# A change to a kernel

A Trainium2 kernel in raw Bass for eight cores. Each change is traced through the code before it is run; then its result is given, and at the end why.

## The inputs

From the reference program:

~~~python
kernel_name = 'mk_seq_preln_d1_jaxref_1024_656095'
def setup_inputs(seed: int = 0):
    np.random.seed(seed)
    _w = jnp.asarray
    def _L0_attn_setup():
        import jax, jax.numpy as jnp
        import numpy as np
        B, S, D = (4, 2048, 1024)
        KD, VD = (1024, 1024)
        key = jax.random.key(seed)
        ks = jax.random.split(key, 9)
        sc_in = 1.0 / np.sqrt(D)
        sc_v = 1.0 / np.sqrt(VD)
        return {'x': jax.random.normal(ks[0], (B, S, D), dtype=jnp.float32), 'Wq': jax.random.normal(ks[1], (KD, D), dtype=jnp.float32) * sc_in, 'bq': jax.random.normal(ks[2], (KD,), dtype=jnp.float32) * 0.01, 'Wk': jax.random.normal(ks[3], (KD, D), dtype=jnp.float32) * sc_in, 'bk': jax.random.normal(ks[4], (KD,), dtype=jnp.float32) * 0.01, 'Wv': jax.random.normal(ks[5], (VD, D), dtype=jnp.float32) * sc_in, 'bv': jax.random.normal(ks[6], (VD,), dtype=jnp.float32) * 0.01, 'Wo': jax.random.normal(ks[7], (D, VD), dtype=jnp.float32) * sc_v, 'bo': jax.random.normal(ks[8], (D,), dtype=jnp.float32) * 0.01}
    _L0_attn_in = _L0_attn_setup()
    def _L0_ffn_setup():
        import jax, jax.numpy as jnp
        import numpy as np
        DIM = 1024
        def _reference_tuple_inner(x, W_r, W_k, W_v, mu_r, mu_k):
            B, T, C = x.shape
            x_prev = jnp.concatenate([jnp.zeros((B, 1, C), x.dtype), x[:, :-1, :]], axis=1)
            xr = mu_r * x + (1.0 - mu_r) * x_prev
            xk = mu_k * x + (1.0 - mu_k) * x_prev
            r = jax.nn.sigmoid(jnp.einsum('btc,dc->btd', xr, W_r))
            k = jnp.einsum('btc,dc->btd', xk, W_k)
            k_act = jnp.square(jax.nn.relu(k))
            out = r * jnp.einsum('btc,dc->btd', k_act, W_v)
            new_state = x[:, -1, :]
            return (out, new_state)
        key = jax.random.key(seed)
        ks = jax.random.split(key, 6)
        B, T, C = (8, 2048, DIM)
        x = jax.random.normal(ks[0], (B, T, C), dtype=jnp.float32)
        s = 1.0 / np.sqrt(C)
        W_r = jax.random.uniform(ks[1], (C, C), jnp.float32, -s, s)
        W_k = jax.random.uniform(ks[2], (C, C), jnp.float32, -s, s)
        W_v = jax.random.uniform(ks[3], (C, C), jnp.float32, -s, s)
        mu_r = jax.random.uniform(ks[4], (C,), jnp.float32)
        mu_k = jax.random.uniform(ks[5], (C,), jnp.float32)
        return {'x': x, 'W_r': W_r, 'W_k': W_k, 'W_v': W_v, 'mu_r': mu_r, 'mu_k': mu_k}
    _L0_ffn_in = _L0_ffn_setup()
    _d = {
        "L0_attn_x": _L0_attn_in["x"],
        "L0_attn_Wq": _L0_attn_in["Wq"],
        "L0_attn_bq": _L0_attn_in["bq"],
        "L0_attn_Wk": _L0_attn_in["Wk"],
        "L0_attn_bk": _L0_attn_in["bk"],
        "L0_attn_Wv": _L0_attn_in["Wv"],
        "L0_attn_bv": _L0_attn_in["bv"],
        "L0_attn_Wo": _L0_attn_in["Wo"],
        "L0_attn_bo": _L0_attn_in["bo"],
        "L0_ffn_W_r": _L0_ffn_in["W_r"],
        "L0_ffn_W_k": _L0_ffn_in["W_k"],
        "L0_ffn_W_v": _L0_ffn_in["W_v"],
        "L0_ffn_mu_r": _L0_ffn_in["mu_r"],
        "L0_ffn_mu_k": _L0_ffn_in["mu_k"],
    }
    _x0 = _d["L0_attn_x"]
    _d["L0_attn_x"] = jax.random.normal(jax.random.fold_in(jax.random.key(seed), 1), (8, 4096, 1024), dtype=_x0.dtype)
    del _x0
    return _d
~~~

## The kernel

This version passes the check below. Parts that the changes do not touch are left out, as marked.

~~~python
import numpy as np
import ml_dtypes
import concourse.bass as bass
import concourse.mybir as mybir
from concourse.bass_utils import run_bass_kernel_spmd
F32 = mybir.dt.float32
BF16 = mybir.dt.bfloat16
AF = mybir.ActivationFunctionType
OP = mybir.AluOpType
D = 1024
NCH = 8
KB = 1024
def build_core(S):
    nc = bass.Bass("TRN2", target_bir_lowering=False)
    assert S % 512 == 0 and S >= 1024
    NU = S // 512
    NBLK = S // 128
    xd = nc.dram_tensor("x", [S, D], F32, kind="ExternalInput")
    wd = {w: nc.dram_tensor(w, [D, D], F32, kind="ExternalInput")
          for w in ("wq", "wk", "wv", "wot", "wk2t", "wrt", "wv2t")}
    bqf = nc.dram_tensor("bqf", [128, 8], F32, kind="ExternalInput")
    bkf = nc.dram_tensor("bkf", [128, 8], F32, kind="ExternalInput")
    bvf = nc.dram_tensor("bvf", [128, 8], F32, kind="ExternalInput")
    murf = nc.dram_tensor("murf", [128, 8], F32, kind="ExternalInput")
    mukf = nc.dram_tensor("mukf", [128, 8], F32, kind="ExternalInput")
    bobd = nc.dram_tensor("bob", [128, D], F32, kind="ExternalInput")
    idbd = nc.dram_tensor("idb", [128, 128], BF16, kind="ExternalInput")
    onbd = nc.dram_tensor("onb", [128, 128], BF16, kind="ExternalInput")
    idfd = nc.dram_tensor("idf", [128, 128], F32, kind="ExternalInput")
    maskd = nc.dram_tensor("mask", [128, 128], F32, kind="ExternalInput")
    epsd = nc.dram_tensor("epsc", [128, 1], F32, kind="ExternalInput")
    yd = nc.dram_tensor("y", [S, D], F32, kind="ExternalOutput")
    kd = nc.dram_tensor("kd", [NU, 128, 8192], BF16, kind="Internal")
    td = nc.dram_tensor("td", [NU, 128, 8192], BF16, kind="Internal")
    vd = nc.dram_tensor("vd", [NBLK, 128, 2048], BF16, kind="Internal")
    wcd = nc.dram_tensor("wcd", [3, 128, 16384], BF16, kind="Internal")
    x1d = nc.dram_tensor("x1d", [NBLK, 128, D], F32, kind="Internal")
    xr3 = xd.ap().rearrange("(n p) m -> n p m", p=128)
    yr3 = yd.ap().rearrange("(n p) m -> n p m", p=128)
    ps = nc.alloc_psum_tensor("ps", [128, 4096], F32)
    def bank(i):
        return ps.ap()[:, (i % 8) * 512:(i % 8 + 1) * 512]
    def bank_pair(i):
        return ps.ap()[:, i * 512:(i + 2) * 512]
    def const(name, shape, dtype=F32):
        return nc.alloc_sbuf_tensor(name, shape, dtype)
    c_idb = const("c_idb", [128, 128], BF16)
# ... lines 48 to 76 left out
    def at(name, kb, shape, dtype=F32):
        per = int(np.prod(shape[1:])) * mybir.dt.size(dtype)
        off = base + int(kb * KB)
        assert off + per <= top, (name, off + per - top)
        return nc.alloc_sbuf_tensor_at(name, shape, dtype, offset=off)
# ... lines 82 to 109 left out
    T = [at("T0", 160, [128, 8192], BF16), at("T1", 32, [128, 8192], BF16)]
    K = [at("K0", 176, [128, 8192], BF16), at("K1", 80, [128, 8192], BF16)]
    V = [at("V0", 64, [128, 8192], BF16), at("V1", 48, [128, 8192], BF16)]
    o_sb = at("o_sb", 96, [128, 4096])
    a_sb = [at(f"a_sb{i}", 112 + 2 * i, [128, 512]) for i in range(2)]
    p_sb = [at(f"p_sb{i}", 116 + 2 * i, [128, 512]) for i in range(2)]
    phl = [at(f"phl{i}", 120 + 2 * i, [128, 1024], BF16) for i in range(2)]
    pT = [at(f"pT{i}", 124 + 2 * i, [128, 1024], BF16) for i in range(2)]
    js = at("js", 128, [128, 512])
    xb = [at(f"xb{i}", 130 + 4 * i, [128, 1024]) for i in range(2)]
    f_w = [at("wk2", 0, [128, 16384], BF16), at("wr", 32, [128, 16384], BF16),
           at("wv2", 80, [128, 16384], BF16)]
    y2T = at("y2T", 64, [128, 513])
# ... lines 123 to 133 left out
    sem = nc.alloc_semaphore
# ... lines 135 to 143 left out
    pe_g = sem("pe_g")
# ... lines 145 to 150 left out
    st_k = [sem("st_k0"), sem("st_k1")]
    st_t = sem("st_t")
    st_v = [sem("st_v0"), sem("st_v1")]
# ... lines 154 to 156 left out
    wc_st = [sem("wc_st0"), sem("wc_st1")]
    t_ld = [sem("t_ld0"), sem("t_ld1")]
    k_ld = [sem("k_ld0"), sem("k_ld1")]
    v_ld = [sem("v_ld0"), sem("v_ld1")]
    xb_ld = [sem("xb_ld0"), sem("xb_ld1")]
    pe_qk = sem("pe_qk")
    ac_abs = sem("ac_abs")
    dv_st = sem("dv_st")
    ac_p = sem("ac_p")
    ac_hi = sem("ac_hi")
    gp_lo = sem("gp_lo")
    pe_t = sem("pe_t")
    dv_pt = sem("dv_pt")
    pe_pv = sem("pe_pv")
    dv_o = sem("dv_o")
    dv_x1 = sem("dv_x1")
    gp_x1 = sem("gp_x1")
    x1_st = [sem(f"x1_st{i}") for i in range(4)]
    fw_ld = [sem(f"fw_ld{i}") for i in range(3)]
    xin_ld = sem("xin_ld")
    f_mv = sem("f_mv")
    f_sq = sem("f_sq")
    f_y = sem("f_y")
# ... lines 180 to 199 left out
    def g_m(i):
        if i < 4:
            return 16 + i
        if i < 8:
            return 21 + i
        return 29 + 2 * (i - 8)
    def g_u(u):
        return 45 + 24 * u
    def g_t(u, mo):
        return g_u(u) + (2 * mo if u + 1 < NU else mo)
    def g_x(u, c):
        return 30 + 2 * c if u == 0 else g_u(u - 1) + 2 * c + 1
    def g_v(u, i):
        return g_u(u) + (16 if u + 1 < NU else 8) + i
    G_ALL = g_v(NU - 1, 7) + 1
    def hi_of(g):
        return g + 1 if g < 20 else g - 4
    items = []
# ... lines 218 to 221 left out
    NI = len(items)
    chunks = [(g, j) for g in range(NU) for j in range(g + 1)]
    NCK = len(chunks)
    epi = [i for i, it in enumerate(items) if it[0] == it[1]]
    epi_no = {i: n for n, i in enumerate(epi)}
    epi_blk = [items[i][0] * 4 + items[i][2] for i in epi]
    def group_end(g):
        return 2 * (g + 1) * (g + 2)
    def c_u(u):
        return 8 + 32 * u
    def c_x(u, c):
        return 7 if u == 0 else c_u(u - 1) + 16 + 2 * c
    def c_v(u, i):
        return c_u(u) + (17 + 2 * i if u + 1 < NU else 16 + i)
    def w24(t, k, c0, n):
        return t.ap()[:, k * 1024 + c0:k * 1024 + c0 + n]
    def hl(t, k, off, c0, n):
        return t.ap()[:, k * 512 + off + c0:k * 512 + off + c0 + n]
    def fw(t, k, off, c0, n):
        return t.ap()[:, k * 2048 + off + c0:k * 2048 + off + c0 + n]
    W_NAMES = ("wq", "wk", "wv", "wot")
    F_NAMES = ("wk2t", "wrt", "wv2t")
    def rows(name, k):
        return wd[name].ap().rearrange("(c p) m -> c p m", p=128)[k]
    def sync_prog(e):
# ... lines 247 to 249 left out
        for dst, src in ((c_idb, idbd), (c_onb, onbd), (c_idf, idfd),
                         (c_mask, maskd), (c_mur, murf), (c_muk, mukf),
                         (c_eps, epsd), (bob, bobd)):
            e.dma_start(out=dst.ap(), in_=src.ap()).then_inc(c_ld, 16)
        for p in range(16, 32):
            if p >= 20:
# ... lines 256 to 261 left out
        def load_x(u):
            if u >= 2:
                e.wait_ge(pe_g, g_x(u - 2, 7) + 1)
            for b in range(4):
                e.dma_start(out=xa[u % 2].ap()[:, b * 1024:(b + 1) * 1024],
                            in_=xr3[u * 4 + b]).then_inc(x_ld[u % 2], 16)
        e.wait_ge(pe_g, 16)
        load_x(0)
        load_x(1)
        def store_k(u):
            e.wait_ge(ps_free, g_x(u, 7) + 1)
            e.dma_start(out=kd.ap()[u], in_=yT[u % 2].ap()
                        ).then_inc(st_k[u % 2], 16)
        def load_t(g):
            e.wait_ge(st_t, 16 * (g + 1))
            if g >= 2:
                e.wait_ge(pe_qk, group_end(g - 2))
            e.dma_start(out=T[g % 2].ap(), in_=td.ap()[g]
                        ).then_inc(t_ld[g % 2], 16)
        def load_k(n):
            j = chunks[n][1]
            e.wait_ge(st_k[j % 2], 16 * (j // 2 + 1))
            if n >= 2:
                e.wait_ge(pe_qk, chunk_end(n - 2))
            e.dma_start(out=K[n % 2].ap(), in_=kd.ap()[j]
                        ).then_inc(k_ld[n % 2], 16)
        def load_v(n):
            j = chunks[n][1]
            e.wait_ge(st_v[0], 32 * (j + 1))
            e.wait_ge(st_v[1], 32 * (j + 1))
            if n >= 2:
                e.wait_ge(pe_pv, chunk_end(n - 2))
            e.dma_start(out=bass.AP(V[n % 2], 0,
                                    [[8192, 128], [2048, 4], [1, 2048]]),
                        in_=bass.AP(vd, j * 4 * 128 * 2048,
                                    [[2048, 128], [128 * 2048, 4], [1, 2048]])
                        ).then_inc(v_ld[n % 2], 16)
        def chunk_end(n):
            return 4 * (n + 1)
        def store_x1(t):
            s = epi_blk[t] % 4
            e.wait_ge(gp_x1, t + 1)
            e.dma_start(out=x1d.ap()[epi_blk[t]],
                        in_=o_sb.ap()[:, s * 1024:(s + 1) * 1024]
                        ).then_inc(x1_st[s], 16)
            if t + 2 < NBLK:
                e.dma_start(out=xb[t % 2].ap(), in_=xr3[epi_blk[t + 2]]
                            ).then_inc(xb_ld[t % 2], 16)
        store_k(0)
        load_x(2) if NU > 2 else None
        for u in range(NU):
            if u == NU - 1:
                load_t(0)
                e.wait_ge(pe_g, g_v(NU - 2, 7) + 1)
                load_k(0)
                load_v(0)
            e.wait_ge(ps_free, g_t(u, 7) + 1)
            e.dma_start(out=td.ap()[u], in_=tS.ap()).then_inc(st_t, 16)
            if u + 1 < NU:
                store_k(u + 1)
                if u + 3 < NU:
                    load_x(u + 3)
            for b in range(4):
                e.wait_ge(ps_free, g_v(u, 2 * b + 1) + 1)
                e.dma_start(out=vd.ap()[4 * u + b], in_=vS[b % 2].ap()
                            ).then_inc(st_v[b % 2], 16)
        e.wait_ge(pe_g, G_ALL)
        load_k(1)
        load_v(1)
        load_t(1)
        e.wait_ge(st_v[0], 32 * NU)
        e.wait_ge(st_v[1], 32 * NU)
        e.wait_ge(wc_st[0], 16 * 12)
        e.wait_ge(wc_st[1], 16 * 12)
        for n in range(2):
            e.dma_start(out=xb[n].ap(), in_=xr3[epi_blk[n]]
                        ).then_inc(xb_ld[n], 16)
        for w in range(1):
            e.dma_start(out=f_w[w].ap(), in_=wcd.ap()[w]
                        ).then_inc(fw_ld[w], 16)
        for n in range(NCK):
            g, j = chunks[n]
            if n + 2 < NCK:
                load_k(n + 2)
            if j == g:
                if g + 2 < NU:
                    load_t(g + 2)
                store_x1(4 * g)
                store_x1(4 * g + 1)
            if n + 2 < NCK:
                load_v(n + 2)
            if j == g:
                store_x1(4 * g + 2)
                store_x1(4 * g + 3)
            if n == NCK - 4:
                load_xin(e, 0)
        e.dma_start(out=f_w[1].ap(), in_=wcd.ap()[1]).then_inc(fw_ld[1], 16)
        e.dma_start(out=f_w[2].ap(), in_=wcd.ap()[2]).then_inc(fw_ld[2], 16)
        for i in range(4):
            e.wait_ge(x1_st[i], 16 * NU)
        load_x1r(e, 0)
        load_x1r(e, 1)
        if NU > 1:
            load_xin(e, 1)
        for u in range(NU):
# ... lines 367 to 373 left out
            if u + 2 < NU:
                load_xin(e, u + 2)
        e.wait_ge(y_st[0], 16 * (NBLK // 2))
        e.wait_ge(y_st[1], 16 * (NBLK // 2))
    def load_xin(e, u):
        if u == 0:
            for i in range(4):
                e.wait_ge(x1_st[i], 16)
        else:
            e.wait_ge(pe_x2, 8 * u)
        for b in range(4):
            e.dma_start(out=xin[b].ap(), in_=x1d.ap()[4 * u + b]
                        ).then_inc(xin_ld, 16)
    def load_x1r(e, t):
        if t >= 2:
            e.wait_ge(y_st[t % 2], 16 * (t // 2))
        e.dma_start(out=x1r[t % 2].ap(), in_=x1d.ap()[t]
                    ).then_inc(x1r_ld[t % 2], 16)
    def tensor_prog(e):
# ... lines 393 to 409 left out
        def product(g, lh, ll, rh, rl, m, h):
            e.wait_ge(ps_free, g - 7)
            for k in range(NCH):
                e.matmul(bank(g), w24(lh, k, m * 128, 128),
                         w24(rh, k, h * 512, 512), start=(k == 0), stop=False)
                e.matmul(bank(g), w24(lh, k, m * 128, 128),
                         w24(rl, k, h * 512, 512), start=False, stop=False)
                mm = e.matmul(bank(g), w24(ll, k, m * 128, 128),
                              w24(rh, k, h * 512, 512), start=False,
                              stop=(k == NCH - 1))
            mm.then_inc(pe_g, 1)
        for g in range(8, 16):
            product(g, w_hi[0], w_lo[0], w_hi[1], w_lo[1], g // 2, g % 2)
        def transposes(u, c):
            g = g_x(u, c)
            e.wait_ge(ln_y, u + 1)
            e.wait_ge(ps_free, g - 7)
            for b in range(4):
                mm = e.transpose(bank(g)[:, b * 128:(b + 1) * 128],
                                 xa[u % 2].ap()[:, b * 1024 + c * 128:
                                                b * 1024 + (c + 1) * 128],
                                 c_idf.ap())
            mm.then_inc(pe_g, 1)
# ... lines 433 to 463 left out
        for u in range(NU):
# ... lines 465 to 481 left out
            for i in range(8):
# ... lines 483 to 485 left out
                for k in range(NCH):
# ... lines 487 to 492 left out
                    mm = e.matmul(bank(g), hl(y, k, 4096, b * 128, 128),
                                  w24(m_hi, k, h * 512, 512), start=False,
                                  stop=(k == NCH - 1))
                mm.then_inc(pe_g, 1)
        e.wait_ge(ps_free, G_ALL)
        def scores(i):
            g, j, s, n = items[i]
            ck = i // 4
            e.wait_ge(t_ld[g % 2], 16 * (g // 2 + 1))
            e.wait_ge(k_ld[ck % 2], 16 * (ck // 2 + 1))
            if i >= 2:
                e.wait_ge(ac_abs, i - 1)
            out = bank(i % 2)[:, 0:n]
            t, kk = T[g % 2], K[ck % 2]
            for k in range(NCH):
                th = t.ap()[:, s * 1024 + k * 128:s * 1024 + (k + 1) * 128]
                tl = t.ap()[:, 4096 + s * 1024 + k * 128:
                            4096 + s * 1024 + (k + 1) * 128]
                e.matmul(out, th, hl(kk, k, 0, 0, n), start=(k == 0),
                         stop=False)
                e.matmul(out, th, hl(kk, k, 4096, 0, n), start=False,
                         stop=False)
                mm = e.matmul(out, tl, hl(kk, k, 0, 0, n), start=False,
                              stop=(k == NCH - 1))
            mm.then_inc(pe_qk, 1)
        def weights_t(i):
            n = items[i][3]
            e.wait_ge(ac_hi, i + 1)
            if i >= 2:
                e.wait_ge(dv_pt, i - 1)
            o = bank(2 + i % 2).bitcast(BF16)
            for kb in range(n // 128):
                e.transpose(o[:, kb * 128:(kb + 1) * 128],
                            phl[i % 2].ap()[:, kb * 128:(kb + 1) * 128],
                            c_idb.ap())
            e.wait_ge(gp_lo, i + 1)
            for kb in range(n // 128):
                mm = e.transpose(
                    o[:, 512 + kb * 128:512 + (kb + 1) * 128],
                    phl[i % 2].ap()[:, 512 + kb * 128:512 + (kb + 1) * 128],
                    c_idb.ap())
            mm.then_inc(pe_t, 1)
        def values(i):
            n = items[i][3]
            ck = i // 4
            e.wait_ge(dv_pt, i + 1)
            e.wait_ge(v_ld[ck % 2], 16 * (ck // 2 + 1))
            if i >= 2:
                e.wait_ge(dv_o, i - 1)
            v, w = V[ck % 2], pT[i % 2]
            for kb in range(n // 128):
                ph = w.ap()[:, kb * 128:(kb + 1) * 128]
                pl = w.ap()[:, 512 + kb * 128:512 + (kb + 1) * 128]
                last = kb == n // 128 - 1
                for h in range(2):
                    o = bank(4 + 2 * (i % 2) + h)
                    vh = fw(v, kb, 0, h * 512, 512)
                    vl = fw(v, kb, 1024, h * 512, 512)
                    e.matmul(o, ph, vh, start=(kb == 0), stop=False)
                    e.matmul(o, ph, vl, start=False, stop=False)
                    mm = e.matmul(o, pl, vh, start=False, stop=last)
            mm.then_inc(pe_pv, 1)
        def bank_ready(g):
            p = g - 8
# ... lines 557 to 559 left out
                e.wait_ge(dv_x2, 8)
                return
            if p < 8:
                if p < 1:
                    e.wait_ge(ac_abs, NI)
                elif p < 3:
                    e.wait_ge(dv_pt, NI)
                else:
                    e.wait_ge(dv_o, NI - 1 if p < 5 else NI)
                return
            u, n = (p - 8) // 32, (p - 8) % 32
# ... lines 571 to 580 left out
        def transposes2(u, c):
            g = c_x(u, c)
            if c == 0 or u > 0:
                e.wait_ge(f_y, u + 1)
            if u > 0:
                bank_ready(g)
            elif c == 0:
                e.wait_ge(ac_abs, NI - 1)
            else:
                e.wait_ge(dv_x2, c)
            for b in range(4):
                mm = e.transpose(bank(g + 1)[:, b * 128:(b + 1) * 128],
                                 xin[b].ap()[:, c * 128:(c + 1) * 128],
                                 c_idf.ap())
            mm.then_inc(pe_x2, 1)
        def keys(u, mo, k):
            o = bank(c_u(u) + mo + 1)
            wh = fw(f_w[0], k, 0, mo * 128, 128)
            wl = fw(f_w[0], k, 1024, mo * 128, 128)
            e.matmul(o, wh, hl(xk, k, 0, 0, 512), start=(k == 0), stop=False)
            e.matmul(o, wh, hl(xk, k, 4096, 0, 512), start=False, stop=False)
            mm = e.matmul(o, wl, hl(xk, k, 0, 0, 512), start=False,
                          stop=(k == NCH - 1))
            if k == NCH - 1:
                mm.then_inc(pe_k, 1)
        for i in range(NI + 2):
            if i < NI:
                scores(i)
            if i == NI - 1:
                transposes2(0, 0)
            if 1 <= i <= NI:
                weights_t(i - 1)
            if i == NI:
                transposes2(0, 1)
            if i >= 2:
                values(i - 2)
        for u in range(NU):
            if u == 0:
                e.wait_ge(fw_ld[0], 16)
                for k in range(NCH):
                    e.wait_ge(ac_kh, k + 1)
# ... lines 622 to 639 left out
            def by_token(g, x, w, i, done):
                b, h = i // 2, i % 2
                for k in range(NCH):
                    th = hl(x, k, 0, b * 128, 128)
                    tl = hl(x, k, 4096, b * 128, 128)
                    wh = fw(w, k, 0, h * 512, 512)
                    wl = fw(w, k, 1024, h * 512, 512)
                    e.matmul(bank(g + 1), th, wh, start=(k == 0), stop=False)
                    e.matmul(bank(g + 1), th, wl, start=False, stop=False)
                    mm = e.matmul(bank(g + 1), tl, wh, start=False,
                                  stop=(k == NCH - 1))
                mm.then_inc(done, 1)
# ... lines 652 to 667 left out
    def vector_prog(e):
# ... lines 669 to 711 left out
        def split(acc, h, l):
            e.tensor_copy(h, acc)
            e.drain()
            e.tensor_tensor(l, acc, h, op=OP.subtract).then_inc(w_spl, 1)
        def lo_of(g, out, hi):
            e.wait_ge(hi_g, hi_of(g))
            e.tensor_tensor(out, bank(g), hi, op=OP.subtract
                            ).then_inc(ps_free, 1)
        def a_evict(g):
            m, h = g // 2, g % 2
            lo_of(g, w24(a_lo, m, h * 512, 512), w24(a_hi, m, h * 512, 512))
# ... lines 723 to 747 left out
        def m_evict(i):
            lo_of(g_m(i), w24(m_lo, i // 2, (i % 2) * 512, 512),
                  w24(m_hi, i // 2, (i % 2) * 512, 512))
        def ln_stats(u, b):
            if b == 0:
                e.wait_ge(x_ld[u % 2], 64 * (u // 2 + 1))
            for h in range(2):
                e.bn_stats(s_bn.ap()[:, (b * 2 + h) * 6:(b * 2 + h + 1) * 6],
                           xa[u % 2].ap()[:, b * 1024 + h * 512:
                                          b * 1024 + (h + 1) * 512])
        def ln_aggr(u):
            e.drain()
            for b in range(4):
                e.bn_aggr(s_mv.ap()[:, b * 2:(b + 1) * 2],
                          s_bn.ap()[:, b * 12:(b + 1) * 12]
                          ).then_inc(ln_mv, 1)
# ... lines 764 to 781 left out
        def x_evict(u, c):
            y = yT[u % 2]
            lo_of(g_x(u, c), hl(y, c, 4096, 0, 512), hl(y, c, 0, 0, 512))
# ... lines 785 to 818 left out
        for u in range(NU):
            for mo in range(NCH):
                g = g_t(u, mo)
                e.wait_ge(hi_g, hi_of(g))
                e.scalar_tensor_tensor(
                    tile4(tS, 4096 + mo * 128), bank4(g),
                    c_ce.ap()[:, mo:mo + 1], tile4(tS, mo * 128),
                    op0=OP.add, op1=OP.subtract).then_inc(ps_free, 1)
                if u + 1 < NU:
                    x_evict(u + 1, mo)
# ... lines 829 to 832 left out
            for b in range(4):
# ... lines 834 to 838 left out
                if u + 2 < NU:
                    ln_norm(u + 2, b)
        e.wait_ge(st_t, 16 * NU)
        e.wait_ge(st_v[0], 32 * NU)
        e.wait_ge(st_v[1], 32 * NU)
        e.wait_ge(wc_st[0], 16 * 12)
        e.wait_ge(wc_st[1], 16 * 12)
        e.wait_ge(st_k[(NU - 1) % 2], 16 * ((NU - 1) // 2 + 1))
        phase = [0] * 4
        def weights_out(i):
            n = items[i][3]
            e.wait_ge(pe_t, i + 1)
            if i >= 2:
                e.wait_ge(pe_pv, i - 1)
            src = bank(2 + i % 2).bitcast(BF16)
            if n == 512:
                e.tensor_copy(pT[i % 2].ap(), src).then_inc(dv_pt, 1)
            else:
                e.tensor_copy(
                    bass.AP(pT[i % 2], 0, [[1024, 128], [512, 2], [1, n]]),
                    src.rearrange("p (h n) -> p h n", h=2)[:, :, 0:n]
                ).then_inc(dv_pt, 1)
        def maximum(i):
            g, j, s, n = items[i]
            a = a_sb[i % 2].ap()
            e.wait_ge(ac_abs, i + 1)
            if j == g:
                e.tensor_tensor(a[:, n - 128:n], a[:, n - 128:n], c_mask.ap(),
                                op=OP.add)
                e.drain()
            if j == 0:
                phase[s] = 0
                start = 0.0
            else:
                start = s_nm.ap()[:, 2 * s + phase[s]:2 * s + phase[s] + 1]
                phase[s] = 1 - phase[s]
            if i >= 2:
                e.wait_ge(ac_p, i - 1)
            new = s_nm.ap()[:, 2 * s + phase[s]:2 * s + phase[s] + 1]
            e.tensor_scalar(js.ap()[:, 0:n], a[:, 0:n], -1.0, start,
                            op0=OP.mult, op1=OP.min, accum_out=new
                            ).then_inc(dv_st, 1)
# ... lines 881 to 932 left out
                                   ).then_inc(dv_mr, 1)
        e.memset(s_car.ap(), 0.0)
        for i in range(NI + 2):
            if 1 <= i <= NI:
                weights_out(i - 1)
            if i < NI:
                maximum(i)
            if i == NI - 1:
# ... lines 941 to 951 left out
        for u in range(NU):
            for mo in range(NCH):
                e.wait_ge(ac_sq, 8 * u + mo + 1)
                if u == 0 and mo == 0:
                    e.wait_ge(gp_x1, NBLK)
                e.tensor_copy(hl(k2, mo, 0, 0, 512), tsq[mo % 2].ap()
                              ).then_inc(dv_k2, 1)
                if u + 1 < NU and mo == 3:
                    e.wait_ge(xin_ld, 64 * (u + 2))
                    ln2_stats(e, wait=False)
            if u + 1 < NU:
                ln2_norm(e, u + 1)
# ... lines 964 to 970 left out
                                ).then_inc(dv_v, 1)
    def ln2_stats(e, wait=True):
        if wait:
            e.wait_ge(xin_ld, 64)
        for b in range(4):
            for h in range(2):
                e.bn_stats(s_bn.ap()[:, (b * 2 + h) * 6:(b * 2 + h + 1) * 6],
                           xin[b].ap()[:, h * 512:(h + 1) * 512])
        e.drain()
        for b in range(4):
            e.bn_aggr(s_mv.ap()[:, b * 2:(b + 1) * 2],
                      s_bn.ap()[:, b * 12:(b + 1) * 12]).then_inc(f_mv, 1)
    def ln2_norm(e, u):
        e.wait_ge(f_sq, u + 1)
        e.reciprocal(s_rinv.ap(), s_rst.ap())
        e.drain()
        for b in range(4):
            mm = e.tensor_scalar(xin[b].ap(), xin[b].ap(),
                                 s_mv.ap()[:, b * 2:b * 2 + 1],
                                 s_rinv.ap()[:, b:b + 1], op0=OP.subtract,
                                 op1=OP.mult)
        mm.then_inc(f_y, 1)
    def tile4(t, off):
        return bass.AP(t, off, [[8192, 128], [1024, 4], [1, 128]])
    def bank4(g):
        return bank(g).rearrange("p (b n) -> p b n", b=4)
    def scalar_prog(e):
        for dst, src in ((c_bk, bkf), (c_bq, bqf), (c_bv, bvf)):
            e.dma_start(out=dst.ap(), in_=src.ap()).then_inc(c_b, 16)
        def piece(p):
            kk, side = p // 2, p % 2
            if p < 16:
                e.wait_ge(q_ld[p], 16)
            else:
                e.wait_ge(w_ld[p % 4], 16 * (p // 4 - 3))
            if p == 16:
                e.wait_ge(w_acc, 8)
                e.wait_ge(w_lg, 8)
            e.copy(w24(w_hi[2 * (kk // 8) + side], kk % 8, 0, 1024),
                   (stq[p] if p < 16 else stg[p % 4]).ap()).then_inc(w_h, 1)
        def hi_out(g, out):
            e.wait_ge(pe_g, g + 1)
            e.copy(out, bank(g)).then_inc(hi_g, 1)
# ... lines 1014 to 1024 left out
        def sqrt_ln(u):
            e.wait_ge(ln_mv, 4 * (u + 1))
            if u > 0:
                e.wait_ge(ln_y, u)
            e.activation(s_rst.ap(), bass.AP(s_mv, 1, [[8, 128], [2, 4]]),
                         AF.Sqrt, bias=c_eps.ap()).then_inc(ln_sq, 1)
        def m_out(i):
            hi_out(g_m(i), w24(m_hi, i // 2, (i % 2) * 512, 512))
        def x_out(u, c):
            if c == 0 and u == 0:
                e.wait_ge(ps_free, 25)
            if c == 0 and u >= 2:
                e.wait_ge(st_k[u % 2], 16 * (u // 2))
            hi_out(g_x(u, c), hl(yT[u % 2], c, 0, 0, 512))
# ... lines 1039 to 1049 left out
        for u in range(NU):
            for mo in range(NCH):
                g = g_t(u, mo)
                if mo == 0 and u > 0:
                    e.wait_ge(st_t, 16 * u)
                if mo == 0 and u == 0:
                    e.wait_ge(ps_free, 25)
                e.wait_ge(pe_g, g + 1)
                e.activation(tile4(tS, mo * 128), bank4(g), AF.Identity,
                             bias=c_ce.ap()[:, mo:mo + 1]).then_inc(hi_g, 1)
                if u + 1 < NU:
                    x_out(u + 1, mo)
            if u + 2 < NU:
                sqrt_ln(u + 2)
            for i in range(8):
                b, h = i // 2, i % 2
                if h == 0 and 4 * u + b >= 2:
                    e.wait_ge(st_v[b % 2], 16 * ((4 * u + b) // 2))
                hi_out(g_v(u, i), vS[b % 2].ap()[:, h * 512:(h + 1) * 512])
        e.wait_ge(st_t, 16 * NU)
        e.wait_ge(st_v[0], 32 * NU)
        e.wait_ge(st_v[1], 32 * NU)
        phase = [0] * 4
        for i in range(NI):
            g, j, s, n = items[i]
            q = i % 2
            a = a_sb[q].ap()[:, 0:n]
            e.wait_ge(pe_qk, i + 1)
            blk = 4 * g + s
            e.activation(a, bank(i % 2)[:, 0:n], AF.Abs, scale=1.0 / 32,
                         bias=s_r.ap()[:, blk:blk + 1]).then_inc(ac_abs, 1)
            e.wait_ge(dv_st, i + 1)
            if i >= 2:
                e.wait_ge(gp_lo, i - 1)
                e.wait_ge(pe_t, i - 1)
            if i >= 4:
                e.wait_ge(dv_o, i - 3)
            if j == 0:
# ... lines 1088 to 1095 left out
            e.activation(p_sb[q].ap()[:, 0:n], a, AF.Exp, bias=new,
                         accum_out=s_lp.ap()[:, i % 4:i % 4 + 1]
                         ).then_inc(ac_p, 1)
            e.activation(phl[q].ap()[:, 0:n], a, AF.Exp, bias=new
                         ).then_inc(ac_hi, 1)
            if i == NI - 7:
                sqrt_ln2(e, 0)
        def mix_hi(u, c):
            n = 8 * u + c
            e.wait_ge(dv_mk, n + 1)
            e.copy(hl(xk, c, 0, 0, 512), xkf.ap()).then_inc(ac_kh, 1)
            e.wait_ge(dv_mr, n + 1)
            e.copy(hl(xr, c, 0, 0, 512), xrf.ap()).then_inc(ac_rh, 1)
        for c in range(NCH):
            mix_hi(0, c)
        for i in range(4):
            e.wait_ge(x1_st[i], 16 * NU)
        for u in range(NU):
            for mo in range(NCH):
# ... lines 1115 to 1136 left out
    def sqrt_ln2(e, u):
        e.wait_ge(f_mv, 4 * (u + 1))
        if u > 0:
            e.wait_ge(f_y, u)
        e.activation(s_rst.ap(), bass.AP(s_mv, 1, [[8, 128], [2, 4]]),
                     AF.Sqrt, bias=c_eps.ap()).then_inc(f_sq, 1)
    def gpsimd_prog(e):
# ... lines 1144 to 1152 left out
        def load_w(n):
            if n >= 2:
                e.wait_ge(wc_l, n - 1)
            e.dma_start(out=wst[n % 2].ap(), in_=rows(F_NAMES[n // 8], n % 8)
                        ).then_inc(wc_ld[n % 2], 16)
        load_w(0)
        for n in range(24):
# ... lines 1160 to 1162 left out
            if n >= 2:
                e.wait_ge(wc_st[n % 2], 16 * (n // 2))
            h, l = whl[n % 2].ap()[:, 0:1024], whl[n % 2].ap()[:, 1024:2048]
            e.tensor_copy(h, wst[n % 2].ap()).then_inc(wc_h, 1)
# ... lines 1167 to 1170 left out
            e.dma_start(out=wcd.ap()[n // 8][:, (n % 8) * 2048:
                                             (n % 8 + 1) * 2048],
                        in_=whl[n % 2].ap()).then_inc(wc_st[n % 2], 16)
        e.wait_ge(st_t, 16 * NU)
        def finish(t):
            s = epi_blk[t] % 4
            o = o_sb.ap()[:, s * 1024:(s + 1) * 1024]
            e.wait_ge(dv_x1, t + 1)
            e.tensor_tensor(o, o, c_bp.ap(), op=OP.add).then_inc(gp_x1, 1)
        for i in range(NI):
            n = items[i][3]
            q = i % 2
            e.wait_ge(ac_hi, i + 1)
            if i >= 2:
                e.wait_ge(pe_t, i - 1)
            e.tensor_tensor(phl[q].ap()[:, 512:512 + n], p_sb[q].ap()[:, 0:n],
                            phl[q].ap()[:, 0:n], op=OP.subtract
                            ).then_inc(gp_lo, 1)
            if i - 2 in epi_no:
                finish(epi_no[i - 2])
        def mix_lo(u, c):
            n = 8 * u + c
            e.wait_ge(ac_kh, n + 1)
            e.tensor_tensor(hl(xk, c, 4096, 0, 512), xkf.ap(),
                            hl(xk, c, 0, 0, 512), op=OP.subtract
                            ).then_inc(gp_kl, 1)
            e.wait_ge(ac_rh, n + 1)
            e.tensor_tensor(hl(xr, c, 4096, 0, 512), xrf.ap(),
                            hl(xr, c, 0, 0, 512), op=OP.subtract
                            ).then_inc(gp_rl, 1)
# ... lines 1201 to 1226 left out
        def _(eng):
            sync_prog(eng)
        @block.tensor
        def _(eng):
            tensor_prog(eng)
        @block.vector
        def _(eng):
            vector_prog(eng)
        @block.scalar
        def _(eng):
            scalar_prog(eng)
        @block.gpsimd
        def _(eng):
            gpsimd_prog(eng)
# ... lines 1241 to 1243 left out
    def mat(name):
        return np.ascontiguousarray(np.asarray(inputs[name], f32))
    def mat_t(name):
        return np.ascontiguousarray(np.asarray(inputs[name], f32).T)
    def fm(name):
        return np.ascontiguousarray(
            np.asarray(inputs[name], f32).reshape(8, 128).T)
# ... lines 1251 to 1275 left out
    Bsz, S, _ = x.shape
# ... lines 1277 to 1288 left out
~~~

## The check

Each version is built for the chip and then run in the instruction-level simulator with its race detector on. The run must end, and the outputs must be finite and agree with the reference within bounds. A version can fail by a data race, a semaphore race, a deadlock, NaN or inf, wrong values, a read of memory that it has not written, or a refusal by the build. The simulator fills memory that was never written with NaN and refuses most reads of bytes that still belong to an earlier tile.

## Change 1, to the kernel above

~~~diff
--- before.py
+++ after.py
@@ -113,10 +113,10 @@
     o_sb = at("o_sb", 96, [128, 4096])
     a_sb = [at(f"a_sb{i}", 112 + 2 * i, [128, 512]) for i in range(2)]
     p_sb = [at(f"p_sb{i}", 116 + 2 * i, [128, 512]) for i in range(2)]
-    phl = [at(f"phl{i}", 120 + 2 * i, [128, 1024], BF16) for i in range(2)]
-    pT = [at(f"pT{i}", 124 + 2 * i, [128, 1024], BF16) for i in range(2)]
-    js = at("js", 128, [128, 512])
-    xb = [at(f"xb{i}", 130 + 4 * i, [128, 1024]) for i in range(2)]
+    phl = [at(f"phl{i}", 120 + 2 * i, [128, 1024], BF16) for i in range(3)]
+    pT = [at(f"pT{i}", 126 + 2 * i, [128, 1024], BF16) for i in range(3)]
+    js = at("js", 132, [128, 512])
+    xb = [at(f"xb{i}", 134 + 4 * i, [128, 1024]) for i in range(2)]
     f_w = [at("wk2", 0, [128, 16384], BF16), at("wr", 32, [128, 16384], BF16),
            at("wv2", 80, [128, 16384], BF16)]
     y2T = at("y2T", 64, [128, 513])
@@ -165,14 +165,14 @@
     ac_p = sem("ac_p")
     ac_hi = sem("ac_hi")
     gp_lo = sem("gp_lo")
-    pe_t = sem("pe_t")
-    dv_pt = sem("dv_pt")
+    t_dn = [sem(f"t_dn{i}") for i in range(3)]
     pe_pv = sem("pe_pv")
     dv_o = sem("dv_o")
     dv_x1 = sem("dv_x1")
     gp_x1 = sem("gp_x1")
     x1_st = [sem(f"x1_st{i}") for i in range(4)]
     fw_ld = [sem(f"fw_ld{i}") for i in range(3)]
+    xin_ld0 = sem("xin_ld0")
     xin_ld = sem("xin_ld")
     f_mv = sem("f_mv")
     f_sq = sem("f_sq")
@@ -227,6 +227,30 @@
     epi_blk = [items[i][0] * 4 + items[i][2] for i in epi]
     def group_end(g):
         return 2 * (g + 1) * (g + 2)
+    def chunk_end(n):
+        return 4 * (n + 1)
+    def load_t(e, g):
+        e.wait_ge(st_t, 16 * (g + 1))
+        if g >= 2:
+            e.wait_ge(pe_qk, group_end(g - 2))
+        e.dma_start(out=T[g % 2].ap(), in_=td.ap()[g]).then_inc(t_ld[g % 2], 16)
+    def load_k(e, n):
+        j = chunks[n][1]
+        e.wait_ge(st_k[j % 2], 16 * (j // 2 + 1))
+        if n >= 2:
+            e.wait_ge(pe_qk, chunk_end(n - 2))
+        e.dma_start(out=K[n % 2].ap(), in_=kd.ap()[j]).then_inc(k_ld[n % 2], 16)
+    def load_v(e, n):
+        j = chunks[n][1]
+        e.wait_ge(st_v[0], 32 * (j + 1))
+        e.wait_ge(st_v[1], 32 * (j + 1))
+        if n >= 2:
+            e.wait_ge(pe_pv, chunk_end(n - 2))
+        e.dma_start(out=bass.AP(V[n % 2], 0,
+                                [[8192, 128], [2048, 4], [1, 2048]]),
+                    in_=bass.AP(vd, j * 4 * 128 * 2048,
+                                [[2048, 128], [128 * 2048, 4], [1, 2048]])
+                    ).then_inc(v_ld[n % 2], 16)
     def c_u(u):
         return 8 + 32 * u
     def c_x(u, c):
@@ -272,49 +296,14 @@
             e.wait_ge(ps_free, g_x(u, 7) + 1)
             e.dma_start(out=kd.ap()[u], in_=yT[u % 2].ap()
                         ).then_inc(st_k[u % 2], 16)
-        def load_t(g):
-            e.wait_ge(st_t, 16 * (g + 1))
-            if g >= 2:
-                e.wait_ge(pe_qk, group_end(g - 2))
-            e.dma_start(out=T[g % 2].ap(), in_=td.ap()[g]
-                        ).then_inc(t_ld[g % 2], 16)
-        def load_k(n):
-            j = chunks[n][1]
-            e.wait_ge(st_k[j % 2], 16 * (j // 2 + 1))
-            if n >= 2:
-                e.wait_ge(pe_qk, chunk_end(n - 2))
-            e.dma_start(out=K[n % 2].ap(), in_=kd.ap()[j]
-                        ).then_inc(k_ld[n % 2], 16)
-        def load_v(n):
-            j = chunks[n][1]
-            e.wait_ge(st_v[0], 32 * (j + 1))
-            e.wait_ge(st_v[1], 32 * (j + 1))
-            if n >= 2:
-                e.wait_ge(pe_pv, chunk_end(n - 2))
-            e.dma_start(out=bass.AP(V[n % 2], 0,
-                                    [[8192, 128], [2048, 4], [1, 2048]]),
-                        in_=bass.AP(vd, j * 4 * 128 * 2048,
-                                    [[2048, 128], [128 * 2048, 4], [1, 2048]])
-                        ).then_inc(v_ld[n % 2], 16)
-        def chunk_end(n):
-            return 4 * (n + 1)
-        def store_x1(t):
-            s = epi_blk[t] % 4
-            e.wait_ge(gp_x1, t + 1)
-            e.dma_start(out=x1d.ap()[epi_blk[t]],
-                        in_=o_sb.ap()[:, s * 1024:(s + 1) * 1024]
-                        ).then_inc(x1_st[s], 16)
-            if t + 2 < NBLK:
-                e.dma_start(out=xb[t % 2].ap(), in_=xr3[epi_blk[t + 2]]
-                            ).then_inc(xb_ld[t % 2], 16)
         store_k(0)
         load_x(2) if NU > 2 else None
         for u in range(NU):
             if u == NU - 1:
-                load_t(0)
+                load_t(e, 0)
                 e.wait_ge(pe_g, g_v(NU - 2, 7) + 1)
-                load_k(0)
-                load_v(0)
+                load_k(e, 0)
+                load_v(e, 0)
             e.wait_ge(ps_free, g_t(u, 7) + 1)
             e.dma_start(out=td.ap()[u], in_=tS.ap()).then_inc(st_t, 16)
             if u + 1 < NU:
@@ -325,36 +314,16 @@
                 e.wait_ge(ps_free, g_v(u, 2 * b + 1) + 1)
                 e.dma_start(out=vd.ap()[4 * u + b], in_=vS[b % 2].ap()
                             ).then_inc(st_v[b % 2], 16)
-        e.wait_ge(pe_g, G_ALL)
-        load_k(1)
-        load_v(1)
-        load_t(1)
-        e.wait_ge(st_v[0], 32 * NU)
-        e.wait_ge(st_v[1], 32 * NU)
-        e.wait_ge(wc_st[0], 16 * 12)
-        e.wait_ge(wc_st[1], 16 * 12)
-        for n in range(2):
-            e.dma_start(out=xb[n].ap(), in_=xr3[epi_blk[n]]
-                        ).then_inc(xb_ld[n], 16)
-        for w in range(1):
-            e.dma_start(out=f_w[w].ap(), in_=wcd.ap()[w]
-                        ).then_inc(fw_ld[w], 16)
-        for n in range(NCK):
-            g, j = chunks[n]
-            if n + 2 < NCK:
-                load_k(n + 2)
-            if j == g:
-                if g + 2 < NU:
-                    load_t(g + 2)
-                store_x1(4 * g)
-                store_x1(4 * g + 1)
-            if n + 2 < NCK:
-                load_v(n + 2)
-            if j == g:
-                store_x1(4 * g + 2)
-                store_x1(4 * g + 3)
-            if n == NCK - 4:
-                load_xin(e, 0)
+        for i in range(NI):
+            n = items[i][3]
+            e.wait_ge(ac_hi, i + 1)
+            e.wait_ge(gp_lo, i + 1)
+            if i >= 3:
+                e.wait_ge(pe_pv, i - 2)
+            e.dma_start_transpose(
+                out=pT[i % 3].ap()[:, 0:2 * n].rearrange("p (b q) -> p b q",
+                                                         q=128),
+                in_=phl[i % 3].ap()[:, 0:2 * n]).then_inc(t_dn[i % 3], 16)
         e.dma_start(out=f_w[1].ap(), in_=wcd.ap()[1]).then_inc(fw_ld[1], 16)
         e.dma_start(out=f_w[2].ap(), in_=wcd.ap()[2]).then_inc(fw_ld[2], 16)
         for i in range(4):
@@ -383,7 +352,7 @@
             e.wait_ge(pe_x2, 8 * u)
         for b in range(4):
             e.dma_start(out=xin[b].ap(), in_=x1d.ap()[4 * u + b]
-                        ).then_inc(xin_ld, 16)
+                        ).then_inc(xin_ld0 if u == 0 else xin_ld, 16)
     def load_x1r(e, t):
         if t >= 2:
             e.wait_ge(y_st[t % 2], 16 * (t // 2))
@@ -500,9 +469,9 @@
             ck = i // 4
             e.wait_ge(t_ld[g % 2], 16 * (g // 2 + 1))
             e.wait_ge(k_ld[ck % 2], 16 * (ck // 2 + 1))
-            if i >= 2:
-                e.wait_ge(ac_abs, i - 1)
-            out = bank(i % 2)[:, 0:n]
+            if i >= 4:
+                e.wait_ge(ac_abs, i - 3)
+            out = bank(i % 4)[:, 0:n]
             t, kk = T[g % 2], K[ck % 2]
             for k in range(NCH):
                 th = t.ap()[:, s * 1024 + k * 128:s * 1024 + (k + 1) * 128]
@@ -515,34 +484,17 @@
                 mm = e.matmul(out, tl, hl(kk, k, 0, 0, n), start=False,
                               stop=(k == NCH - 1))
             mm.then_inc(pe_qk, 1)
-        def weights_t(i):
-            n = items[i][3]
-            e.wait_ge(ac_hi, i + 1)
-            if i >= 2:
-                e.wait_ge(dv_pt, i - 1)
-            o = bank(2 + i % 2).bitcast(BF16)
-            for kb in range(n // 128):
-                e.transpose(o[:, kb * 128:(kb + 1) * 128],
-                            phl[i % 2].ap()[:, kb * 128:(kb + 1) * 128],
-                            c_idb.ap())
-            e.wait_ge(gp_lo, i + 1)
-            for kb in range(n // 128):
-                mm = e.transpose(
-                    o[:, 512 + kb * 128:512 + (kb + 1) * 128],
-                    phl[i % 2].ap()[:, 512 + kb * 128:512 + (kb + 1) * 128],
-                    c_idb.ap())
-            mm.then_inc(pe_t, 1)
         def values(i):
             n = items[i][3]
             ck = i // 4
-            e.wait_ge(dv_pt, i + 1)
+            e.wait_ge(t_dn[i % 3], 16 * (i // 3 + 1))
             e.wait_ge(v_ld[ck % 2], 16 * (ck // 2 + 1))
             if i >= 2:
                 e.wait_ge(dv_o, i - 1)
-            v, w = V[ck % 2], pT[i % 2]
+            v, w = V[ck % 2], pT[i % 3]
             for kb in range(n // 128):
                 ph = w.ap()[:, kb * 128:(kb + 1) * 128]
-                pl = w.ap()[:, 512 + kb * 128:512 + (kb + 1) * 128]
+                pl = w.ap()[:, n + kb * 128:n + (kb + 1) * 128]
                 last = kb == n // 128 - 1
                 for h in range(2):
                     o = bank(4 + 2 * (i % 2) + h)
@@ -560,10 +512,8 @@
                 e.wait_ge(dv_x2, 8)
                 return
             if p < 8:
-                if p < 1:
+                if p < 3:
                     e.wait_ge(ac_abs, NI)
-                elif p < 3:
-                    e.wait_ge(dv_pt, NI)
                 else:
                     e.wait_ge(dv_o, NI - 1 if p < 5 else NI)
                 return
@@ -608,8 +558,6 @@
                 scores(i)
             if i == NI - 1:
                 transposes2(0, 0)
-            if 1 <= i <= NI:
-                weights_t(i - 1)
             if i == NI:
                 transposes2(0, 1)
             if i >= 2:
@@ -845,19 +793,6 @@
         e.wait_ge(wc_st[1], 16 * 12)
         e.wait_ge(st_k[(NU - 1) % 2], 16 * ((NU - 1) // 2 + 1))
         phase = [0] * 4
-        def weights_out(i):
-            n = items[i][3]
-            e.wait_ge(pe_t, i + 1)
-            if i >= 2:
-                e.wait_ge(pe_pv, i - 1)
-            src = bank(2 + i % 2).bitcast(BF16)
-            if n == 512:
-                e.tensor_copy(pT[i % 2].ap(), src).then_inc(dv_pt, 1)
-            else:
-                e.tensor_copy(
-                    bass.AP(pT[i % 2], 0, [[1024, 128], [512, 2], [1, n]]),
-                    src.rearrange("p (h n) -> p h n", h=2)[:, :, 0:n]
-                ).then_inc(dv_pt, 1)
         def maximum(i):
             g, j, s, n = items[i]
             a = a_sb[i % 2].ap()
@@ -933,8 +868,6 @@
                                    ).then_inc(dv_mr, 1)
         e.memset(s_car.ap(), 0.0)
         for i in range(NI + 2):
-            if 1 <= i <= NI:
-                weights_out(i - 1)
             if i < NI:
                 maximum(i)
             if i == NI - 1:
@@ -957,7 +890,7 @@
                 e.tensor_copy(hl(k2, mo, 0, 0, 512), tsq[mo % 2].ap()
                               ).then_inc(dv_k2, 1)
                 if u + 1 < NU and mo == 3:
-                    e.wait_ge(xin_ld, 64 * (u + 2))
+                    e.wait_ge(xin_ld, 64 * (u + 1))
                     ln2_stats(e, wait=False)
             if u + 1 < NU:
                 ln2_norm(e, u + 1)
@@ -971,7 +904,7 @@
                                 ).then_inc(dv_v, 1)
     def ln2_stats(e, wait=True):
         if wait:
-            e.wait_ge(xin_ld, 64)
+            e.wait_ge(xin_ld0, 64)
         for b in range(4):
             for h in range(2):
                 e.bn_stats(s_bn.ap()[:, (b * 2 + h) * 6:(b * 2 + h + 1) * 6],
@@ -1066,9 +999,13 @@
                 if h == 0 and 4 * u + b >= 2:
                     e.wait_ge(st_v[b % 2], 16 * ((4 * u + b) // 2))
                 hi_out(g_v(u, i), vS[b % 2].ap()[:, h * 512:(h + 1) * 512])
+        e.wait_ge(pe_g, G_ALL)
         e.wait_ge(st_t, 16 * NU)
         e.wait_ge(st_v[0], 32 * NU)
         e.wait_ge(st_v[1], 32 * NU)
+        load_k(e, 1)
+        load_v(e, 1)
+        load_t(e, 1)
         phase = [0] * 4
         for i in range(NI):
             g, j, s, n = items[i]
@@ -1076,12 +1013,13 @@
             a = a_sb[q].ap()[:, 0:n]
             e.wait_ge(pe_qk, i + 1)
             blk = 4 * g + s
-            e.activation(a, bank(i % 2)[:, 0:n], AF.Abs, scale=1.0 / 32,
+            e.activation(a, bank(i % 4)[:, 0:n], AF.Abs, scale=1.0 / 32,
                          bias=s_r.ap()[:, blk:blk + 1]).then_inc(ac_abs, 1)
             e.wait_ge(dv_st, i + 1)
             if i >= 2:
                 e.wait_ge(gp_lo, i - 1)
-                e.wait_ge(pe_t, i - 1)
+            if i >= 3:
+                e.wait_ge(t_dn[i % 3], 16 * (i // 3))
             if i >= 4:
                 e.wait_ge(dv_o, i - 3)
             if j == 0:
@@ -1096,8 +1034,16 @@
             e.activation(p_sb[q].ap()[:, 0:n], a, AF.Exp, bias=new,
                          accum_out=s_lp.ap()[:, i % 4:i % 4 + 1]
                          ).then_inc(ac_p, 1)
-            e.activation(phl[q].ap()[:, 0:n], a, AF.Exp, bias=new
+            e.activation(phl[i % 3].ap()[:, 0:n], a, AF.Exp, bias=new
                          ).then_inc(ac_hi, 1)
+            ck = i // 4
+            if i % 4 == 0 and 1 <= ck < NCK - 1:
+                load_k(e, ck + 1)
+                if chunks[ck - 1][0] == chunks[ck - 1][1] and \
+                        chunks[ck - 1][0] + 2 < NU:
+                    load_t(e, chunks[ck - 1][0] + 2)
+            if i % 4 == 2 and 1 <= ck < NCK - 1:
+                load_v(e, ck + 1)
             if i == NI - 7:
                 sqrt_ln2(e, 0)
         def mix_hi(u, c):
@@ -1172,22 +1118,38 @@
                                              (n % 8 + 1) * 2048],
                         in_=whl[n % 2].ap()).then_inc(wc_st[n % 2], 16)
         e.wait_ge(st_t, 16 * NU)
+        e.wait_ge(st_v[0], 32 * NU)
+        e.wait_ge(st_v[1], 32 * NU)
+        e.wait_ge(wc_st[0], 16 * 12)
+        e.wait_ge(wc_st[1], 16 * 12)
+        for n in range(2):
+            e.dma_start(out=xb[n].ap(), in_=xr3[epi_blk[n]]
+                        ).then_inc(xb_ld[n], 16)
         def finish(t):
             s = epi_blk[t] % 4
             o = o_sb.ap()[:, s * 1024:(s + 1) * 1024]
             e.wait_ge(dv_x1, t + 1)
             e.tensor_tensor(o, o, c_bp.ap(), op=OP.add).then_inc(gp_x1, 1)
+            e.wait_ge(gp_x1, t + 1)
+            e.dma_start(out=x1d.ap()[epi_blk[t]], in_=o
+                        ).then_inc(x1_st[s], 16)
+            if t + 2 < NBLK:
+                e.dma_start(out=xb[t % 2].ap(), in_=xr3[epi_blk[t + 2]]
+                            ).then_inc(xb_ld[t % 2], 16)
         for i in range(NI):
             n = items[i][3]
             q = i % 2
             e.wait_ge(ac_hi, i + 1)
-            if i >= 2:
-                e.wait_ge(pe_t, i - 1)
-            e.tensor_tensor(phl[q].ap()[:, 512:512 + n], p_sb[q].ap()[:, 0:n],
-                            phl[q].ap()[:, 0:n], op=OP.subtract
+            e.tensor_tensor(phl[i % 3].ap()[:, n:2 * n], p_sb[q].ap()[:, 0:n],
+                            phl[i % 3].ap()[:, 0:n], op=OP.subtract
                             ).then_inc(gp_lo, 1)
             if i - 2 in epi_no:
                 finish(epi_no[i - 2])
+            if i == 6:
+                e.dma_start(out=f_w[0].ap(), in_=wcd.ap()[0]
+                            ).then_inc(fw_ld[0], 16)
+            if i == NI - 13:
+                load_xin(e, 0)
         def mix_lo(u, c):
             n = 8 * u + c
             e.wait_ge(ac_kh, n + 1)
~~~

### Trace

1. The diff in order.
   - Layout: `phl` and `pT` get three slots each (120–126, 126–132), `js` moves to 132 and `xb` to 134–142.
   - Semaphores: `pe_t` and `dv_pt` give way to `t_dn[3]`; `xin_ld0` is new.
   - `load_t`, `load_k`, `load_v` and `chunk_end` are hoisted, and the three loads take an engine.
   - `sync_prog`: the chunk loop with `store_x1`, the loads and `load_xin(e, 0)` goes; a loop of `dma_start_transpose` from `phl` to `pT` comes.
   - `tensor_prog`: scores go to `bank(i % 4)`, `weights_t` goes, `values` reads `pT[i % 3]`, and `bank_ready` changes.
   - `vector_prog`: `weights_out` goes and the `xin_ld` counts change.
   - `scalar_prog`: waits on `t_dn`, and K, V and T loads are issued.
   - `gpsimd_prog`: `xb` loads, x1 stores, `f_w[0]` and `load_xin(e, 0)`.

2. Sizes. x is (8, 4096, 1024), so S = 4096 per core, NU = 8, NBLK = 32, NCK = 36 and NI = `group_end(7)` = 2·8·9 = 144. A `phl` or `pT` slot is 1024·2 = 2 KiB, so 120..126 and 126..132 abut without overlap, `js` is 132..134, and `xb` is 134..142. T0 starts at 160. The offsets of `xin` and the other FFN buffers lie in left-out lines, so a clash in 138..142 cannot be judged.

3. Transposed layout. For n = 512 the source is `phl[:, 0:1024]`, eight 128-column blocks; for n = 128 it is two. Gpsimd writes the low half at `n:2 * n`, and `values` reads `pl` at `n + kb * 128`. Output block b is the transpose of source block b, so high and low land where they are read. The dtype is BF16, the issuer is SP and the destination is SBUF; the Trainium skill's DMA page names these three among its terms for a DMA transpose. All transposes share the SP stream, so the page's warning about two transposing streams does not apply.

4. Slot reuse in `phl` and `pT`. ACT at i = 3 waits `t_dn[0] >= 16`, the transpose of item 0. At i = 70 it waits `t_dn[1] >= 368`, and item 67 is the 23rd in that slot: 23·16 = 368. At i = 143 it waits `t_dn[2] >= 752`, 47·16, item 140. Sync before item i waits `pe_pv >= i - 2`, so `values(i - 3)` has finished with that `pT` slot. Gpsimd's low write follows `ac_hi`, which carries ACT's wait. The three-slot rotation is ordered.

5. Score banks. `scores(i)` waits `ac_abs >= i - 3`, so Abs of item i-4 has read `bank(i % 4)`. `transposes2(0, 0)` uses bank 8 mod 8 = 0, last used by item 140; its wait `ac_abs >= 143` covers that. `bank_ready` for p = 0, 1, 2 concerns banks 1, 2, 3 (items 141, 142, 143) and waits `ac_abs >= 144`. Banks 4 to 7 keep `dv_o`. No bank conflict follows.

6. Could ACT block on its own loads? At i = 4, `load_k(e, 2)` waits `pe_qk >= 4`, already met by `pe_qk >= 5`. `load_t(e, 2)` wants `group_end(0)` = 4. At i = 6, `load_v(e, 2)` waits `pe_pv >= 4`; `values(3)` is issued in PE iteration 5, ahead of `scores(6)`, whose `pe_qk` of 7 ACT has seen. At ck = 34, i = 136, chunk 35 is loaded. Every wait is behind work already ordered, so no cycle.

7. Mixed issuers. `t_ld[0]` rises from sync for group 0 and from ACT for group 2. The second is issued after `pe_qk >= 4`, which follows PE's wait on the first 16, so these increments are ordered. `xin_ld0` carries the first 64; vector's `64 * (u + 1)` then counts loads 1 to u+1 on `xin_ld`.

8. Gpsimd's early loads. `xb` waits for `st_t`, all `st_v` and both `wc_st`; the last `vd` stores follow `ps_free` of G_ALL, so projections are over. `f_w[0]` at i == 6 comes after the `wc_st` waits and `ac_hi >= 7`. The final two `finish` calls (items 142, 143) are in left-out lines.

9. Waits removed with the sync loop. The old loop ended with `store_x1(4 * g + 3)` at t = 31, holding sync at `e.wait_ge(gp_x1, t + 1)` = 32: every item accumulated and finished. The next printed lines are unchanged: `e.dma_start(out=f_w[1].ap(), in_=wcd.ap()[1])` and the same for `f_w[2]`. What now holds them? The last trip, i = 143, waits `ac_hi >= 144`, `gp_lo >= 144` and `pe_pv >= 141`, then only issues the transpose. The `x1_st` waits come after both loads.

10. Bytes under `f_w[1]`. `at("wr", 32, [128, 16384], BF16)` is 32 KiB: 32..64. V1 is `at("V1", 48, [128, 8192], BF16)`: 48..64. Chunk 35 holds items 140..143 and 35 % 2 = 1, so `values(140)` to `values(143)` read V1. `pe_pv >= 141` covers item 140 only. Item 143 cannot have run at all: it waits `t_dn[2] >= 16 * 48`, which the transpose issued just before raises on completion. Could queue order rescue it? Both DMAs are on sync, but the reader is PE, after the transpose completes; nothing delays the load for it. The write to V1 and those reads are unordered on every schedule.

11. Bytes under `f_w[2]`. `at("wv2", 80, ...)` covers 80..112; `o_sb` is 96..112. Vector's accumulation of the last items, gpsimd's `tensor_tensor(o, o, ...)` and the x1 stores, now on gpsimd, still use `o_sb`, and sync waits on none of `dv_o`, `gp_x1` or `x1_st` beforehand. A second unordered overlap. T1 and K1 are safe, since `ac_hi >= 144` implies all scores are done.

12. Weighing. The layout, transposes, banks and load order close. The loss of the `gp_x1` wait does not: the weight loads onto V1 and `o_sb` are not ordered after the last items, irrespective of timing. Wrong values could result too, but the race detector should report the unordered access first. The forecast is a data race.

Verdict before the run: it fails with a data race (chance of passing: 4 in 100).

### Result

The version failed with a data race.

~~~text
RaceCondition: Single-core race (core 0)
WRITE(wr_119) without proper synchronization with prior op READ(V1_103) which is PE instruction #10727, but this WRITE is only synchronized with PE instructions through #10692. The current op is SDMA packets on HWDGE queue of SP (qSPDynamicHW) engines 0,1,2,3,4,5,6,7,8,9,10,11,12,13,14,15 (#267 on engine 0).
Prior Instruction I-13066 :  PE Matmult out=[dt.float32@ps_set+2048:[[4096, 128], [1, 512]]] in=[dt.bfloat16@V1_103_set:[[8192, 128], [1, 512]], dt.bfloat16@pT1_113_set+256:[[1024, 128], [1, 128]]] start_tensor_calc=False stop_tensor_calc=False tile_size=(128, 128) tile_position=(0, 0) 
Current Instruction I-932 :  SP DMACopy out=[dt.bfloat16@wr_119_set:[[16384, 128], [1, 16384]]] in=[dt.bfloat16@wcd_set+2097152:[[16384, 128], [1, 16384]]] queue=qSPDynamicHW mode=Copy oob_is_err=True cce_op=AluOpType.bypass single_packet=False ant_dge_precooked=True  update:S[fw_ld1]+=16
~~~

## Trying a fix

Steps 9 and 10 found the reported fault: the SP write to `wr` meets a PE read of `V1`, #10727, while its waits reach PE only through #10692. `pT1` and PSUM offset 2048 fit item 142. Step 11's `o_sb` overlap needs its own wait, after the Pool-issued stores.

~~~diff
--- before.py
+++ after.py
@@ -325,8 +325,9 @@
                                                          q=128),
                 in_=phl[i % 3].ap()[:, 0:2 * n]).then_inc(t_dn[i % 3], 16)
+        e.wait_ge(pe_pv, NI)
         e.dma_start(out=f_w[1].ap(), in_=wcd.ap()[1]).then_inc(fw_ld[1], 16)
-        e.dma_start(out=f_w[2].ap(), in_=wcd.ap()[2]).then_inc(fw_ld[2], 16)
         for i in range(4):
             e.wait_ge(x1_st[i], 16 * NU)
+        e.dma_start(out=f_w[2].ap(), in_=wcd.ap()[2]).then_inc(fw_ld[2], 16)
         load_x1r(e, 0)
         load_x1r(e, 1)
~~~

`pe_pv >= 144` puts every V1 read before the `wr` load. The four `x1_st` counts of 128 put the last stores, and the sums before them, ahead of `wv2`. No printed line makes `values` or `finish` wait for either weight load, so no cycle is seen. The remaining risk is a second fault hidden so far, above all the moved `xb` at 134 to 142 against FFN buffers whose offsets are left out. Chance of passing: 80 in 100.

The patched version passed the check.

The run confirms that the patched order passes the simulator's check; the version was not run on a chip. The fault is cured: the `f_w[1]` load now waits for all 144 items and the `f_w[2]` load for the x1 stores. Given up is the overlap of these loads with the last items and stores. The move of the `f_w[2]` load was not run alone, so its part is not proven.

## Why change 1 failed

A load's write must be ordered after the last reads and writes of the bytes under it, by a wait, an explicit drain, a chain of these or an order that its queue really gives; the rule comes from the message and the layout. Before the change `store_x1(31)` held sync at `gp_x1` = 32, past the last values and the last sums in `o_sb`, and the x1 stores were in sync's own program, where within one ring a later packet's write comes after an earlier packet's read. The Trainium skill's overview says engines synchronize only through semaphores, so a chip could read weights as V.

The trace in hindsight. The forecast was right. Step 10 decided it, with the wait value, bytes and items; step 9 found the removed wait. Step 10's "cannot have run at all" says more than the code shows: the transpose could complete and item 143 run before the load writes, and what is missing is an order either way. NI = 144, 47·16 = 752 and the 16 KiB overlap recount correctly. Step 11's second overlap was not reported, since the run stopped at the first; the patched version does not have it. The passing run supports the closures of steps 3 to 7 in the simulator. Steps 2 and 8 left `xin` and the last `finish` calls to unprinted lines, and the patched version keeps both.

To carry over. When a queue's loop is moved to other engines, list the waits and the queue order that the loop, up to its last trip, gave the instructions after it, and check each later load's byte range against the buffers whose last readers those waits covered.
